# A change to a kernel

A Trainium2 kernel in raw Bass for eight cores. Each change is traced through the code before it is run; then its result is given, and at the end why.

## The inputs

From the reference program:

~~~python
kernel_name = 'mk_seq_postln_d1_jaxref_1024_2c7802'
~~~

The reference program's inputs, by name, type and shape, before any split over the cores:

~~~text
L0_attn_src: float32 [32, 2048, 1024]
L0_attn_ln1_g: float32 [1024]
L0_attn_ln1_b: float32 [1024]
L0_attn_ln2_g: float32 [1024]
L0_attn_ln2_b: float32 [1024]
L0_attn_W1: float32 [1024, 4096]
L0_attn_b1: float32 [4096]
L0_attn_W2: float32 [4096, 1024]
L0_attn_b2: float32 [1024]
L0_ffn_routing_token: float32 [1024]
L0_ffn_gamma_light: float32 [1024]
L0_ffn_w1_light: float32 [1024, 512]
L0_ffn_b1_light: float32 [512]
L0_ffn_w2_light: float32 [512, 1024]
L0_ffn_b2_light: float32 [1024]
L0_ffn_gamma_heavy: float32 [1024]
L0_ffn_w1_heavy: float32 [1024, 4096]
L0_ffn_b1_heavy: float32 [4096]
L0_ffn_w2_heavy: float32 [4096, 1024]
L0_ffn_b2_heavy: float32 [1024]
~~~

## The kernel

This version passes the check below. Parts that the changes do not touch are left out, as marked.

~~~python
import numpy as np
from contextlib import ExitStack
import concourse.bass as bass
import concourse.mybir as mybir
import ml_dtypes
F32 = mybir.dt.float32
F32R = mybir.dt.float32r
BF16 = mybir.dt.bfloat16
I32 = mybir.dt.int32
AF = mybir.ActivationFunctionType
ALU = mybir.AluOpType
AX = mybir.AxisListType
R, S, D, H = 4, 2048, 1024, 16
DFF, LH = 4096, 512
NB_A = R * S // 512
NB_H = R * 1024 // 512
NSTEP = NB_A + NB_H
EPS_LN = 1e-5
SHIFT = 80.0
N_ITERS = 50
FTZ_DN = float(2.0 ** -24)
FTZ_UP = float(2.0 ** 24)
SQRT_D = float(np.sqrt(np.float32(1024.0)))
SBASE = 9376
VW = 65
NW = 8
BIG = float(np.float32(2.0) ** 127 * (2.0 - 2.0 ** -7))
class Sig:
    def __init__(self, nc, es, name, counts):
        self.sem = es.enter_context(nc.semaphore(name))
        self.name = name
        self.n = 0
        self.known = counts["built"]
        self.counts = counts.setdefault(name, {})
    def mark(self, *key, by=1):
        self.n += by
        self.counts[key] = self.n
        return self.sem
    def also(self, *key):
        self.counts[key] = self.n
    def at(self, *key):
        return self.counts[key] if self.known else 1
def attention_units(b):
    first, last = b % 4 == 0, b % 4 == 3
    c = [(0, 0, 3, 0)] + ([] if first else [(-2, 0, 1, 384)])
    e = ([] if first else [(-1, 0, 2, 0)]) + ([] if last else [(4, 2, 2, 256)])
    d = ([] if last else [(5, 3, 1, 0)]) + [(3, 1, 3, 128)]
    return [c, e, [(1, 0, 4, 0)], [(2, 0, 4, 0)], d]
def unit_span(unit):
    return min(c for _, _, _, c in unit), max(c + 128 * n for _, _, n, c in unit)
def p_column(b, kt, q):
    for u, unit in enumerate(attention_units(b)):
        for k, q0, n, c in unit:
            if k == kt and q0 <= q < q0 + n:
                return u, c + (q - q0) * 128
    return None
def mask_span(b, u):
    first, last = b % 4 == 0, b % 4 == 3
    return ((256, 384 if first else 512, 0),
            (256 if first else 128, 256 if last else 384, 256 if first else 128),
            (384, 512, 0),
            (0, 128, 256),
            (128 if last else 0, 256, 256))[u]
def unit_at(k):
    return divmod(k - 4, 5) if 4 <= k < 44 else None
def sums_at(k):
    return divmod(k - 9, 5) if 9 <= k < 49 and (k - 9) % 5 < 4 else None
def hidden_at(k):
    return (k + 16) % 32
def tick_of(f):
    return (f + 16) % 32
OUT_ORDER = ((4, 5, 6, 7, 0, 1, 2, 3), (0, 1, 2, 3, 4, 5, 6, 7))
def routing_plan():
    plan = {}
    for r in range(R):
        s, k = 4 * r + 4, 32
        parts = [p for i in range(N_ITERS) for p in (("u", i), ("m", i), ("a", i))] + [("f", 0), ("t", 0), ("c", 0)]
        if r < R - 1:
            for p in parts:
                plan.setdefault((s, k), []).append((r, *p))
                s, k = (s, k + 1) if k < 63 else (s + 1, 0)
        else:
            for p in parts:
                plan.setdefault((s, k), []).append((r, *p))
                if p[0] != "m":
                    s, k = (s, k + 1) if k < 63 else (s + 1, 32)
    return plan
ROUTE = routing_plan()
def emit(counts):
    nc = bass.Bass("TRN2", target_bir_lowering=False, dynamic_dma_scratch_size=8192)
    es = ExitStack()
    def sig(name):
        return Sig(nc, es, name, counts)
    def din(name, shape):
        return nc.dram_tensor(name, shape, F32, kind="ExternalInput").ap()
    x_in = din("x", [R, S, D]).rearrange("r s d -> (r s) d")
    out_d = nc.dram_tensor("out", [R, S, D], F32, kind="ExternalOutput").ap().rearrange("r s d -> (r s) d")
    W1d, W2d = din("W1", [32 * 128, D]), din("W2", [32 * 128, D])
    w1ld, w2ld = din("w1l", [4 * 128, D]), din("w2l", [4 * 128, D])
    w1hd, w2hd = din("w1h", [32 * 128, D]), din("w2h", [32 * 128, D])
    ln1_g, ln1_b, ln2_g, ln2_b, b2d, rtd = (
        din(n, [D]) for n in ("ln1_g", "ln1_b", "ln2_g", "ln2_b", "b2", "rt"))
    b2ld, b2hd = din("b2l", [1, D]), din("b2h", [1, D])
    b1c_d, b1lc_d, b1hc_d = din("b1c", [128, 32]), din("b1lc", [128, 4]), din("b1hc", [128, 32])
    g1c_d, o1c_d, glc_d, ghc_d = (din(n, [128, 8]) for n in ("g1c", "o1c", "glc", "ghc"))
    def scratch(name, shape, dtype):
        return nc.dram_tensor(name, shape, dtype, kind="Internal").ap()
    W1b, W2b = scratch("W1b", [32 * 128, D], BF16), scratch("W2b", [32 * 128, D], BF16)
    w1lb, w2lb = scratch("w1lb", [4 * 128, D], BF16), scratch("w2lb", [4 * 128, D], BF16)
    w1hb, w2hb = scratch("w1hb", [32 * 128, D], BF16), scratch("w2hb", [32 * 128, D], BF16)
    yn_d = [scratch(f"yn{r}", [S, D], BF16) for r in range(R)]
    z_d = [scratch(f"z{r}", [S, D], F32) for r in range(R)]
    scr_d = scratch("scr", [R, S], F32)
    lst_d = [scratch(f"lst{r}", [S, 1], I32) for r in range(R)]
    kk, qq = np.arange(128)[:, None], np.arange(128)[None, :]
    later = np.where(kk >= qq, np.float32(BIG), np.float32(0.0))
    earlier = np.where(kk <= qq, np.float32(BIG), np.float32(0.0))
    bf = ml_dtypes.bfloat16
    mk_d = nc.inline_tensor(np.concatenate([later, later, earlier, earlier], 1).astype(bf), "mk_c").ap()
    idf_d = nc.inline_tensor(np.eye(128, dtype=np.float32), "idf_c").ap()
    idb_d = nc.inline_tensor(np.eye(128, dtype=np.float32).astype(bf), "idb_c").ap()
    ones_d = nc.inline_tensor(np.ones((128, 128), np.float32), "ones_c").ap()
    sel = np.zeros((2, 256), np.float32)
    sel[0, 0:128] = 1.0
    sel[1, 128:256] = 1.0
    sel_d = nc.inline_tensor(sel.astype(bf), "sel_c").ap()
    tri_d = nc.inline_tensor((qq < kk).astype(bf), "tri_c").ap()
    nsh_d = nc.inline_tensor(np.tile(np.array([[-SHIFT, EPS_LN]], np.float32), (128, 1)), "nsh_c").ap()
    tok_d = nc.inline_tensor((np.arange(16)[None, :] * 128 + np.arange(128)[:, None]).astype(np.int32),
                             "tok_c").ap()
    off = [SBASE]
    def sba(name, shape, dtype, at=None):
        per = int(np.prod(shape[1:])) * mybir.dt.size(dtype)
        if at is None:
            at = off[0]
            off[0] = at + ((per + 31) // 32) * 32
        return nc.alloc_sbuf_tensor_at(name, shape, dtype, offset=at).ap()
    X = sba("X", [128, 12 * D], F32)
    XTA = sba("XTA", [128, 8 * 1024], F32R)
    V = sba("V", [128, 8 * H * VW], BF16)
    P = sba("P", [128, 8 * 2 * 512], BF16)
    l_at = off[0]
    HTL = sba("HTL", [128, 4 * 512], BF16)
    JK = sba("JK", [128, 1024], BF16, at=l_at)
    XT = sba("XT", [128, 8 * 512], BF16)
    h_at = off[0]
    HT = sba("HT", [128, 32 * 512], BF16)
    XS = sba("XS", [128, 4 * D], F32, at=h_at)
    YT = sba("YT", [128, 8 * 512], BF16, at=h_at + 8 * 1024)
    W = sba("W", [128, NW * 1024], BF16)
    G1, O1, G2, O2, RT = (sba(n, [128, D], F32) for n in ("G1", "O1", "G2", "O2", "RT"))
    NBF = sba("NBF", [128, 4 * D], BF16)
    TMP = sba("TMP", [128, 256], F32)
    B2X = sba("B2X", [128, D], F32, at=h_at)
    RB = sba("RB", [128, 1024], F32)
    IDF, IDB = sba("IDF", [128, 128], F32), sba("IDB", [128, 128], BF16)
    ONES = sba("ONES", [128, 128], F32)
    SEL = sba("SEL", [2, 256], BF16)
    B2T = sba("B2T", [2, D], BF16)
    MK = sba("MK", [128, 512], BF16)
    TRI = sba("TRI", [128, 128], BF16)
    TOK = sba("TOK", [128, 16], I32)
    NSH = sba("NSH", [128, 2], F32)
    B1C, B1HC, B1LC = sba("B1C", [128, 32], F32), sba("B1HC", [128, 32], F32), sba("B1LC", [128, 4], F32)
    G1C, O1C, GLC, GHC = (sba(n, [128, 8], F32) for n in ("G1C", "O1C", "GLC", "GHC"))
    SC = sba("SC", [128, R * 16], F32)
    U16, R16 = sba("U16", [128, 16], F32), sba("R16", [128, 16], F32)
    EX = sba("EX", [128, 16], F32)
    SUM, LNS, AC = sba("SUM", [128, 1], F32), sba("LNS", [128, 1], F32), sba("AC", [128, 1], F32)
    GP = sba("GP", [128, 16 * 5], F32)
    RNK, RNKI = sba("RNK", [128, 16], F32), sba("RNKI", [128, 16], I32)
    IDX, IDXG = sba("IDX", [128, R * 8], I32), sba("IDXG", [128, R * 8], I32)
    FL2 = sba("FL2", [16, 128], F32)
    RSC = sba("RSC", [128, 8], F32)
    BNS, AGG, RS, NBI = {}, {}, {}, {}
    for kind in ("ln1", "ln2", "ln3", "ln4"):
        BNS[kind] = sba("BNS" + kind, [128, 4 * 12], F32)
        AGG[kind] = sba("AGG" + kind, [128, 8], F32)
        RS[kind] = sba("RS" + kind, [128, 4], F32)
        NBI[kind] = sba("NBI" + kind, [128, 4], F32)
    N2, SC2, BI2 = sba("N2", [128, 4], F32), sba("SC2", [128, 4], F32), sba("BI2", [128, 4], F32)
    assert off[0] <= 229344, f"sbuf layout overflow: {off[0]}"
    PS = es.enter_context(nc.psum_tensor("ps", [128, 8, 512], F32))
    d_first, d_const, d_b2x, d_rows = sig("d_first"), sig("d_const"), sig("d_b2x"), sig("d_rows")
    d_w1c = [sig(f"d_w1c{i}") for i in range(8)]
    d_w2c = [sig(f"d_w2c{i}") for i in range(8)]
    d_wlc, d_whc = sig("d_wlc"), sig("d_whc")
    d_w = [sig(f"d_w{i}") for i in range(NW)]
    d_x = [sig(f"d_x{i}") for i in range(12)]
    d_xs, d_xa, d_yn, d_z, d_out, d_yg, d_os = (
        [sig(f"{n}{i}") for i in range(4)] for n in ("d_xs", "d_xa", "d_yn", "d_z", "d_out", "d_yg", "d_os"))
    d_zg = [sig(f"d_zg{i}") for i in range(8)]
    d_score, d_rb, d_lst, d_idx = sig("d_score"), sig("d_rb"), sig("d_lst"), sig("d_idx")
    landings = (d_first, d_const, d_b2x, d_rows, *d_w1c, *d_w2c, d_wlc, d_whc, *d_w, *d_x, *d_xs, *d_xa, *d_yn, *d_z,
                *d_out, *d_yg, *d_zg, *d_os, d_score, d_rb, d_lst, d_idx)
    totals = counts.setdefault("totals", {})
    p_s, p_pv, p_h, p_y, p_lh, p_ly, p_t, p_r = (
        sig(n) for n in ("p_s", "p_pv", "p_h", "p_y", "p_lh", "p_ly", "p_t", "p_r"))
    v_add, v_sub, v_x1, v_y2 = (sig(n) for n in ("v_add", "v_sub", "v_x1", "v_y2"))
    v_set, v_mask, v_rcp, v_tmp, v_relu, v_y, v_z, v_bn, v_ag, v_ln, v_t, v_dot, v_rt, v_rank = (
        sig(n) for n in ("v_set", "v_mask", "v_rcp", "v_tmp", "v_relu", "v_y", "v_z", "v_bn", "v_ag", "v_ln",
                         "v_t", "v_dot", "v_rt", "v_rank"))
    s_exp, s_act, s_lg, s_nb, s_ap, s_rs, s_rt, s_v = (
        sig(n) for n in ("s_exp", "s_act", "s_lg", "s_nb", "s_ap", "s_rs", "s_rt", "s_v"))
    g_set = sig("g_set")
    freed = counts.setdefault("freed", {})
    users = [None] * 8
    sems = {s.name: s.sem for s in (v_tmp, v_relu, v_y, v_z, v_t, v_rt, s_exp, s_act, s_lg, s_rt)}
    def take(te, key, *banks):
        for i in banks:
            if users[i] in freed and (i == banks[0] or users[i] != users[banks[0]]):
                name, n = freed[users[i]]
                te.wait_ge(sems[name], n)
            users[i] = key
    def release(s, *key):
        freed[key] = (s.name, s.n)
    wseq = []
    for s in range(NSTEP):
        for k in range(32):
            wseq.append(("h", s, k))
            if k == 22 and 1 <= s <= NB_A:
                wseq += [("lh", s - 1, f) for f in range(4)]
        if 1 <= s <= NB_A:
            wseq += [("lo", s - 1, dh, f2) for dh in range(2) for f2 in range(2)]
        wseq += [("y", s, dh, 2 * fb + j) for dh in range(2) for fb in OUT_ORDER[dh] for j in range(2)]
    wpos = {key: n for n, key in enumerate(wseq)}
    def w_tile(key):
        n = wpos[key] % NW
        return W[:, n * 1024:(n + 1) * 1024]
    def w_wait(te, key):
        n = wpos[key]
        te.wait_ge(d_w[n % NW].sem, d_w[n % NW].at(n))
    def xslot(b, i):
        return (4 * b + i) % 12
    def xtile(b, i, c0=0, c1=D):
        return X[:, xslot(b, i) * D + c0:xslot(b, i) * D + c1]
    def x0_tiles(b):
        return [g for g in range(4 * b + 2, 4 * b + 6) if 0 <= g < R * 16]
    def x0_source(b, g, ds):
        c = ds * 128
        return X[:, (g % 12) * D + c:(g % 12) * D + c + 128] if b < 2 else \
            XS[:, (g - 4 * b - 2) * D + c:(g - 4 * b - 2) * D + c + 128]
    def light(s):
        return s - 1 if 1 <= s <= NB_A else None
    def fill_ticks(s):
        out = {}
        if light(s) is not None:
            out.update({17 + f: ("y", s - 1, f) for f in range(4)})
        if s + 1 < NSTEP:
            out.update({57 + f: ("x1", s + 1, f) for f in range(4)})
        if s + 1 < NB_A:
            out.update({2 + 2 * f: ("x0", s + 1, f) for f in range(8)})
        return out
    def rank_ticks(s):
        if s == 20:
            return {**{4 + t: (3, t, 0) for t in range(16)}, **{36 + t: (3, t, 1) for t in range(16)}}
        if 8 <= s <= 17 and s % 4 < 2:
            return {36 + t: (s // 4 - 2, t, s % 4) for t in range(16)}
        return {}
    def out_groups(k):
        return [(g // 32, (g % 32) // 4, g % 4) for g in (2 * (k - 32), 2 * (k - 32) + 1)]
    def sync_program(se):
        for g in range(12):
            se.dma_start(out=X[:, g * D:(g + 1) * D], in_=x_in[g * 128:(g + 1) * 128, :]).then_inc(
                d_x[g].mark(g // 4, by=16), 16)
            if g == 0:
                for dst, src in ((IDF, idf_d), (NSH, nsh_d), (MK, mk_d)):
                    se.dma_start(out=dst[:], in_=src).then_inc(d_first.mark("all", by=16), 16)
            if g == 5:
                for dst, src in ((IDB, idb_d), (ONES, ones_d), (SEL, sel_d), (TRI, tri_d), (TOK, tok_d),
                                 (B1C, b1c_d), (B1HC, b1hc_d), (B1LC, b1lc_d), (G1C, g1c_d), (O1C, o1c_d),
                                 (GLC, glc_d), (GHC, ghc_d)):
                    se.dma_start(out=dst[:], in_=src).then_inc(d_const.mark("small", by=16), 16)
        for dst, src in ((G1, ln1_g), (O1, ln1_b), (G2, ln2_g), (O2, ln2_b), (RT, rtd), (B2X, b2d)):
            se.dma_start(out=dst[:], in_=src.partition_broadcast(128)).then_inc(d_b2x.mark("all", by=16), 16)
        for s in range(NSTEP):
            sync_step(se, s)
        for i in landings:
            se.wait_ge(i.sem, totals.get(i.name, 1))
    def sync_weight(se, key):
        n = wpos[key]
        if n >= NW:
            old = wseq[n - NW]
            if old[0] == "h":
                se.wait_ge(p_h.sem, p_h.at(old[1], old[2]))
            elif old[0] == "lh":
                se.wait_ge(p_lh.sem, p_lh.at(old[1], old[2]))
            elif old[0] == "lo":
                se.wait_ge(p_ly.sem, p_ly.at(old[1], old[2], "w", old[3]))
            else:
                se.wait_ge(p_y.sem, p_y.at(old[1], old[2], "w", old[3]))
        if key[0] == "h":
            s, k = key[1:]
            f = hidden_at(k)
            src = (W1b if s < NB_A else w1hb)[f * 128:(f + 1) * 128, :]
            if s == 0 and f % 4 == 0:
                se.wait_ge(d_w1c[f // 4].sem, d_w1c[f // 4].at("all"))
            if s == NB_A and k == 0:
                se.wait_ge(d_whc.sem, d_whc.at(15))
        elif key[0] == "lh":
            if key[1] == 0 and key[2] == 0:
                se.wait_ge(d_wlc.sem, d_wlc.at("all"))
# ... lines 303 to 313 left out
    def sync_scores(se, r):
        se.wait_ge(v_rt.sem, v_rt.at(r, "c"))
        se.dma_start(out=scr_d[r].rearrange("(a b) -> a b", b=128), in_=FL2[:]).then_inc(
            d_score.mark(r, by=16), 16)
    def sync_rank_half(se, r, h):
        if h == 0:
            se.wait_ge(d_score.sem, d_score.at(r))
            if r:
                se.wait_ge(v_rank.sem, v_rank.at(r - 1, 15, 1))
        else:
            se.wait_ge(v_rank.sem, v_rank.at(r, 15, 0))
        se.dma_start(out=RB[:], in_=scr_d[r, h * 1024:(h + 1) * 1024].partition_broadcast(128)).then_inc(
            d_rb.mark(r, h, by=16), 16)
# ... lines 327 to 381 left out
    def gpsimd_cast(ge, dst, src, n, sg, key):
        ge.dma_start(out=dst[n * 512:(n + 1) * 512, :], in_=src[n * 512:(n + 1) * 512, :]).then_inc(
            sg.mark(key, by=16), 16)
    def gpsimd_program(ge):
        for n in (4, 5, 6, 7, 0, 1, 2, 3):
            gpsimd_cast(ge, W1b, W1d, n, d_w1c[n], "all")
        ge.dma_start(out=B2T[0:1, :], in_=b2ld).then_inc(d_rows.mark("rows", by=16), 16)
        ge.dma_start(out=B2T[1:2, :], in_=b2hd).then_inc(d_rows.mark("rows", by=16), 16)
        for n in (2, 3, 0, 1, 6, 7, 4, 5):
            gpsimd_cast(ge, W2b, W2d, n, d_w2c[n], "all")
        gpsimd_cast(ge, w1lb, w1ld, 0, d_wlc, "a")
        gpsimd_cast(ge, w2lb, w2ld, 0, d_wlc, "all")
        for s in range(NSTEP):
            gpsimd_step(ge, s)
        gpsimd_scatter(ge, NSTEP - 1)
    def gpsimd_scatter(ge, s):
        for i in range(4):
            r, k = (s - NB_A) // 2, 4 * ((s - NB_A) % 2) + i
            ge.wait_ge(g_set.sem, g_set.at("idx", r))
            ge.wait_ge(d_out[i].sem, d_out[i].at(NB_A - 1))
            ge.wait_ge(s_ap.sem, s_ap.at("ln4", s, i))
            ge.indirect_dma_start(
                out=out_d, out_offset=bass.IndirectOffsetOnAxis(ap=IDXG[:, r * 8 + k:r * 8 + k + 1], axis=0),
                in_=xtile(s, i), in_offset=None).then_inc(d_os[i].mark(s, by=16), 16)
# ... lines 406 to 458 left out
    forders = [0]
    def t_bank():
        return 7
    def f_bank():
        forders[0] += 1
        return forders[0] % 4
    banks = counts.setdefault("banks", {})
    def tensor_fill(te, kind, b, f):
        bk = t_bank()
        key = (kind, b, f)
        banks[key] = bk
        if kind == "x0":
            tiles = x0_tiles(b)
            if f == 0:
                for g in tiles:
                    if b < 2:
                        te.wait_ge(d_x[g % 12].sem, d_x[g % 12].at(g // 4))
                    else:
                        te.wait_ge(d_xs[g - 4 * b - 2].sem, d_xs[g - 4 * b - 2].at(b))
            take(te, key, bk)
            for g in tiles:
                c = x0_column(b, g)
                i = te.transpose(PS[:, bk, c:c + 128], x0_source(b, g, f), IDF[:])
        else:
            if f == 0:
                for i in range(4):
# ... lines 485 to 488 left out
                    else:
                        te.wait_ge(d_yg[i].sem, d_yg[i].at(b))
            take(te, key, bk)
            pb = PS[:, bk, :].bitcast(BF16)
            for j in range(8):
                d2, i = divmod(j, 4)
# ... lines 495 to 498 left out
    def x0_column(b, g):
        return sorted(x0_tiles(b), key=lambda t: t % 8).index(g) * 128
    def s_bank(b, p, u):
        return (4, 0, 2)[(p * 5 + u) % 3] if b == 0 else 4
    def tensor_unit(te, b, p, u):
        b0 = s_bank(b, p, u)
        unit = attention_units(b)[u]
        if u == 0:
            te.wait_ge(v_t.sem, v_t.at("x0", b, p))
        take(te, ("s", b, p, u), b0, b0 + 1)
        for kt, q0, nq, c in unit:
            ks = (4 * b + kt) % 8
            qs = (4 * b + q0) % 8
            for h in range(2):
                i = te.matmul(PS[:, b0 + h, c:c + nq * 128],
                              XTA[h * 64:h * 64 + 64, p * 1024 + ks * 128:p * 1024 + ks * 128 + 128],
                              XTA[h * 64:h * 64 + 64, p * 1024 + qs * 128:p * 1024 + (qs + nq) * 128],
                              start=True, stop=True, tile_position=(h * 64, 0))
        i.then_inc(p_s.mark(b, p, u), 1)
    def key_tiles(b, q):
        return [kt for kt in range(q - 2, q + 3) if p_column(b, kt, q) is not None]
    def tensor_pv(te, b, p, q):
        half = q // 2
        if q % 2 == 0:
            take(te, ("o", b, p, half), 6)
        if q == 0:
            te.wait_ge(v_mask.sem, v_mask.at(b, p, 3))
            if p == 0:
                te.wait_ge(v_set.sem, v_set.at("ones"))
                te.wait_ge(s_v.sem, s_v.at(x0_tiles(b)[-1]))
        elif q == 1:
            te.wait_ge(v_mask.sem, v_mask.at(b, p, 4))
        for h in range(2):
            kts = key_tiles(b, q)
            for kt in kts:
                u, c = p_column(b, kt, q)
                at = ((p * 5 + u) % 8) * 1024 + h * 512 + c
                v0 = ((4 * b + kt) % 8) * H * VW + (2 * p + h) * VW
                o0 = ((q % 2) * 2 + h) * VW
                i = te.matmul(PS[:, 6, o0:o0 + VW], P[:, at:at + 128], V[:, v0:v0 + VW],
                              start=(kt == kts[0]), stop=(kt == kts[-1]))
        if q % 2:
            i.then_inc(p_pv.mark(b, p, half), 1)
    def tensor_att(te, b, k):
        if sums_at(k):
            tensor_pv(te, b, *sums_at(k))
        if unit_at(k):
            tensor_unit(te, b, *unit_at(k))
    def tensor_hidden(te, s, k):
        bk = f_bank()
        banks["h", s, k] = bk
        w_wait(te, ("h", s, k))
        if k == 0:
            te.wait_ge(v_t.sem, v_t.at("x1", s, 3))
        take(te, ("h", s, k), bk)
        wt = w_tile(("h", s, k))
        for ds in range(8):
            i = te.matmul(PS[:, bk, :], wt[:, ds * 128:ds * 128 + 128], XT[:, ds * 512:ds * 512 + 512],
                          start=(ds == 0), stop=(ds == 7))
        i.then_inc(p_h.mark(s, k), 1)
    def tensor_out(te, s, dh, n, tt):
        key = ("y", s, dh, tt)
        fb = OUT_ORDER[dh][n]
        if n == 0:
            banks[key] = f_bank()
            take(te, key, banks[key])
        bk = banks[key]
        if tt == 0:
            w_wait(te, ("y", s, dh, 2 * fb))
            w_wait(te, ("y", s, dh, 2 * fb + 1))
            if dh == 0:
                te.wait_ge(s_act.sem, s_act.at(s, tick_of(4 * fb + 3)))
                if s < NB_A:
                    te.wait_ge(v_relu.sem, v_relu.at(s, tick_of(4 * fb + 2)))
        if n == 0 and s >= NB_A:
            te.matmul(PS[:, bk, :], SEL[0:2, 128:256], B2T[0:2, dh * 512:dh * 512 + 512], start=True, stop=False)
        for fs in range(4 * fb, 4 * fb + 4):
            wt = w_tile(("y", s, dh, fs // 2))
            i = te.matmul(PS[:, bk, :], HT[:, fs * 512 + tt * 128:fs * 512 + tt * 128 + 128],
                          wt[:, (fs % 2) * 512:(fs % 2) * 512 + 512],
                          start=(n == 0 and fs == 4 * fb and s < NB_A), stop=(n == 7 and fs == 4 * fb + 3))
            if tt == 3 and fs % 2:
                i.then_inc(p_y.mark(s, dh, "w", fs // 2), 1)
                if n == 7 and fs == 4 * fb + 3:
                    p_y.also(s, dh, 3)
        if n == 7 and tt < 3:
            i.then_inc(p_y.mark(s, dh, tt), 1)
    def tensor_light_hidden(te, b):
        te.wait_ge(v_t.sem, v_t.at("y", b, 3))
        for f in range(4):
            bk = f_bank()
            banks["lh", b, f] = bk
            w_wait(te, ("lh", b, f))
            take(te, ("lh", b, f), bk)
            wt = w_tile(("lh", b, f))
            for ds in range(8):
                i = te.matmul(PS[:, bk, :], wt[:, ds * 128:ds * 128 + 128], YT[:, ds * 512:ds * 512 + 512],
                              start=(ds == 0), stop=(ds == 7))
            i.then_inc(p_lh.mark(b, f), 1)
    def tensor_light_out(te, b):
        te.wait_ge(s_lg.sem, s_lg.at(b, 3))
        te.wait_ge(d_rows.sem, d_rows.at("rows"))
        for dh in range(2):
            w_wait(te, ("lo", b, dh, 0))
            w_wait(te, ("lo", b, dh, 1))
            for tt in range(4):
                bk = f_bank()
                banks["ly", b, dh, tt] = bk
                take(te, ("ly", b, dh, tt), bk)
                te.matmul(PS[:, bk, :], SEL[0:2, 0:128], B2T[0:2, dh * 512:dh * 512 + 512], start=True, stop=False)
                for fs in range(4):
                    wt = w_tile(("lo", b, dh, fs // 2))
                    i = te.matmul(PS[:, bk, :], HTL[:, fs * 512 + tt * 128:fs * 512 + tt * 128 + 128],
                                  wt[:, (fs % 2) * 512:(fs % 2) * 512 + 512], start=False, stop=(fs == 3))
                    if tt == 3 and fs % 2:
                        i.then_inc(p_ly.mark(b, dh, "w", fs // 2), 1)
                        if fs == 3:
                            p_ly.also(b, dh, 3)
                if tt < 3:
                    i.then_inc(p_ly.mark(b, dh, tt), 1)
    def tensor_route(te, s, k):
        for r, part, i in ROUTE.get((s, k), ()):
            if part == "m":
                te.wait_ge(s_rt.sem, s_rt.at(r, i, "exp"))
                bk = t_bank()
                banks["lse", r, i] = bk
                take(te, ("lse", r, i), bk)
                te.matmul(PS[:, bk, 0:1], ONES[:], SUM[:], start=True, stop=True).then_inc(p_r.mark(r, i), 1)
            elif part == "c":
                te.wait_ge(v_rt.sem, v_rt.at(r, "ftz"))
                bk = t_bank()
                banks["flat", r] = bk
                take(te, ("flat", r), bk)
                te.transpose(PS[0:16, bk, 0:128], R16[:], IDF[:]).then_inc(p_r.mark(r, "flat"), 1)
    def tensor_program(te):
        te.wait_ge(d_first.sem, d_first.at("all"))
        for b in (-1, 0):
            for f in range(8):
                tensor_fill(te, "x0", b, f)
        for k in range(64):
            tensor_att(te, 0, k)
        te.wait_ge(d_const.sem, d_const.at("small"))
        for f in range(4):
            tensor_fill(te, "x1", 0, f)
        for s in range(NSTEP):
            ticks = fill_ticks(s)
            for k in range(64):
                if k < 32:
                    tensor_hidden(te, s, k)
                else:
                    for dh, n, tt in out_groups(k):
                        tensor_out(te, s, dh, n, tt)
                if s + 1 < NB_A:
                    tensor_att(te, s + 1, k)
                if k in ticks:
                    tensor_fill(te, *ticks[k])
                tensor_route(te, s, k)
                if light(s) is not None:
                    if k == 22:
                        tensor_light_hidden(te, s - 1)
                    if k == 31:
                        tensor_light_out(te, s - 1)
    def vector_fill(ve, kind, b, f):
        ve.wait_ge(p_t.sem, p_t.at(kind, b, f))
        bk = banks.get((kind, b, f), 6)
        if kind == "x0":
            tiles = sorted(x0_tiles(b), key=lambda t: t % 8)
            dst = XTA.rearrange("p (d s c) -> p d s c", s=8, c=128)[:, f]
            runs = []
            for g in tiles:
                if runs and runs[-1][-1] == g % 8 - 1:
                    runs[-1].append(g % 8)
                else:
                    runs.append([g % 8])
            c = 0
            for run in runs:
                i = ve.tensor_copy(dst[:, run[0]:run[-1] + 1, :],
                                   PS[:, bk, c:c + 128 * len(run)].rearrange("p (s c) -> p s c", c=128))
                c += 128 * len(run)
            i.then_inc(v_t.mark(kind, b, f), 1)
        else:
            pb = PS[:, bk, :].bitcast(BF16)
            for d2 in range(2):
                ds = 2 * f + d2
                src = pb[:, d2 * 512:d2 * 512 + 512]
                if kind == "y":
                    i = ve.tensor_scalar(YT[:, ds * 512:ds * 512 + 512], src, GLC[:, ds:ds + 1], None, ALU.mult)
                elif b < NB_A:
                    i = ve.tensor_scalar(XT[:, ds * 512:ds * 512 + 512], src, G1C[:, ds:ds + 1],
                                         O1C[:, ds:ds + 1], ALU.mult, ALU.add)
                else:
                    i = ve.tensor_scalar(XT[:, ds * 512:ds * 512 + 512], src, GHC[:, ds:ds + 1], None, ALU.mult)
            i.then_inc(v_t.mark(kind, b, f), 1)
        release(v_t, kind, b, f)
    def vector_mask(ve, b, p, u):
        c0, c1, m0 = mask_span(b, u)
        ve.wait_ge(s_exp.sem, s_exp.at(b, p, u))
        at = ((p * 5 + u) % 8) * 1024
        pv = P[:, at:at + 1024].rearrange("p (h c) -> p h c", c=512)[:, :, c0:c1]
        ve.tensor_tensor(pv, pv, MK[:, m0:m0 + c1 - c0].unsqueeze(1).to_broadcast([128, 2, c1 - c0]),
                         ALU.min).then_inc(v_mask.mark(b, p, u), 1)
    def vector_evac(ve, b, p, half):
        ve.wait_ge(p_pv.sem, p_pv.at(b, p, half))
        o = PS[:, 6, 0:4 * VW].rearrange("p (a e) -> p a e", e=VW)
        rsc = RSC[:, half * 4:half * 4 + 4]
        ve.reciprocal(rsc, o[:, :, 64:65].squeeze(2)).then_inc(v_rcp.mark(b, p, half), 1)
        ve.wait_ge(v_rcp.sem, v_rcp.at(b, p, half))
        if p or half:
            ve.wait_ge(v_add.sem, v_add.at(b, *((p, 0) if half else (p - 1, 1))))
        elif b:
            ve.wait_ge(v_add.sem, v_add.at(b - 1, 7, 1))
        ve.tensor_tensor(TMP[:].rearrange("p (a d) -> p a d", d=64), o[:, :, 0:64],
                         rsc.unsqueeze(2).to_broadcast([128, 4, 64]), ALU.mult).then_inc(v_tmp.mark(b, p, half), 1)
        release(v_tmp, "o", b, p, half)
        if p == 0:
            for i in (2 * half, 2 * half + 1):
                ve.wait_ge(d_x[xslot(b, i)].sem, d_x[xslot(b, i)].at(b))
        ve.wait_ge(v_tmp.sem, v_tmp.at(b, p, half))
        sl = xslot(b, 2 * half)
        xs = X.rearrange("p (s c) -> p s c", c=D)[:, sl:sl + 2, p * 128:(p + 1) * 128]
        ve.tensor_tensor(xs, xs, TMP[:].rearrange("p (q c) -> p q c", c=128), ALU.add).then_inc(
            v_add.mark(b, p, half), 1)
    def vector_att(ve, b, k):
        if sums_at(k) and sums_at(k)[1] % 2:
            p, q = sums_at(k)
            vector_evac(ve, b, p, q // 2)
        if unit_at(k - 1):
            vector_mask(ve, b, *unit_at(k - 1))
    def vector_affine(ve, kind, b, i, part):
        x = xtile(b, i)
        gain, offset = (G1, O1) if kind == "ln1" else (G2, O2)
        if part == 0:
            ve.scalar_tensor_tensor(x, x, AGG[kind][:, 2 * i:2 * i + 1], gain[:], ALU.subtract,
                                    ALU.mult).then_inc(v_sub.mark(kind, b, i), 1)
        else:
            ve.wait_ge(v_sub.sem, v_sub.at(kind, b, i))
            ve.scalar_tensor_tensor(x, x, RS[kind][:, i:i + 1], offset[:], ALU.mult, ALU.add).then_inc(
                (v_x1 if kind == "ln1" else v_y2).mark(b, i), 1)
    def vector_bn(ve, kind, b, i, half):
        ve.bn_stats(out=BNS[kind][:, i * 12 + half * 6:i * 12 + half * 6 + 6],
                    in_=xtile(b, i, half * 512, half * 512 + 512)).then_inc(v_bn.mark(kind, b, i, half), 1)
    def vector_aggr(ve, kind, b, i):
        ve.wait_ge(v_bn.sem, v_bn.at(kind, b, i, 1))
        ve.bn_aggr(out=AGG[kind][:, 2 * i:2 * i + 2],
                   in_=BNS[kind][:, i * 12:i * 12 + 12].rearrange("p (c s) -> p c s", s=6)).then_inc(
            v_ag.mark(kind, b, i), 1)
# ... lines 745 to 760 left out
    def vector_scale3(ve, b):
        ve.wait_ge(s_rs.sem, s_rs.at("norm", b))
        ve.scalar_tensor_tensor(SC2[:], N2[:], SQRT_D, RS["ln3"][:], ALU.mult, ALU.mult).then_inc(
            v_ln.mark("ln3", b, "sc2"), 1)
        ve.scalar_tensor_tensor(BI2[:], N2[:], SQRT_D, NBI["ln3"][:], ALU.mult, ALU.mult).then_inc(
            v_ln.mark("ln3", b, "bi2"), 1)
    def vector_y(ve, s, dh, tt):
        ve.wait_ge(p_y.sem, p_y.at(s, dh, tt))
        if dh == 0:
            if s < NB_A:
                ve.wait_ge(v_x1.sem, v_x1.at(s, tt))
            else:
                ve.wait_ge(d_zg[s % 2 * 4 + tt].sem, d_zg[s % 2 * 4 + tt].at(s))
        x = xtile(s, tt, dh * 512, dh * 512 + 512)
        ve.tensor_tensor(x, PS[:, banks.get(("y", s, dh, tt), 0), :], x, ALU.add).then_inc(v_y.mark(s, dh, tt), 1)
        release(v_y, "y", s, dh, tt)
    def vector_route(ve, s, k):
        for r, part, i in ROUTE.get((s, k), ()):
            sc = SC[:, r * 16:r * 16 + 16]
            if part in ("u", "f"):
# ... lines 781 to 783 left out
                else:
                    n = i if part == "u" else N_ITERS
                    ve.wait_ge(v_rt.sem, v_rt.at(r, n - 1, "a"))
                    ve.tensor_scalar(U16[:], sc, AC[:, 0:1], 0.0, ALU.add, ALU.min).then_inc(
                        v_rt.mark(r, n, "u"), 1)
            elif part == "a":
                ve.wait_ge(s_rt.sem, s_rt.at(r, i, "ln"))
                if i == 0:
                    j = ve.tensor_scalar(AC[:], LNS[:], -0.1, None, ALU.mult)
                else:
                    j = ve.scalar_tensor_tensor(AC[:], LNS[:], -0.1, AC[:], ALU.mult, ALU.add)
                j.then_inc(v_rt.mark(r, i, "a"), 1)
            elif part == "t":
# ... lines 797 to 799 left out
            elif part == "c":
                ve.wait_ge(p_r.sem, p_r.at(r, "flat"))
                ve.tensor_copy(FL2[:], PS[0:16, banks.get(("flat", r), 6), 0:128]).then_inc(v_rt.mark(r, "c"), 1)
                release(v_rt, "flat", r)
    junk = []
# ... lines 805 to 832 left out
    def vector_rank_end(ve, r):
        ve.wait_ge(v_rank.sem, v_rank.at(r, 15, 1))
        ve.reduce_sum(RNK[:], GP[:].rearrange("p (a b) -> p a b", b=5), axis=AX.X).then_inc(v_rank.mark(r, "sum"), 1)
        ve.wait_ge(v_rank.sem, v_rank.at(r, "sum"))
        if r:
            ve.wait_ge(d_lst.sem, d_lst.at(r - 1))
        ve.tensor_copy(RNKI[:], RNK[:]).then_inc(v_rank.mark(r, "int"), 1)
# ... lines 840 to 859 left out
    def vector_ln1(ve, b, i):
        if i == 0:
            ve.wait_ge(v_add.sem, v_add.at(b, 7, 1))
        vector_bn(ve, "ln1", b, i, 0)
        vector_bn(ve, "ln1", b, i, 1)
        vector_aggr(ve, "ln1", b, i)
    def vector_step(ve, s):
# ... lines 867 to 872 left out
        for k in range(64):
            if k < 32 and s < NB_A and k % 2 == 0:
                f = hidden_at(k)
                ve.wait_ge(p_h.sem, p_h.at(s, k))
                ve.tensor_scalar(HT[:, f * 512:(f + 1) * 512], PS[:, banks.get(("h", s, k), 0), :], B1C[:, f:f + 1],
                                 0.0, ALU.add, ALU.max).then_inc(v_relu.mark(s, k), 1)
                release(v_relu, "h", s, k)
# ... lines 880 to 884 left out
            if lb is not None:
# ... lines 886 to 902 left out
                if k == 31:
                    for dh in range(2):
                        for tt in range(4):
                            ve.wait_ge(p_ly.sem, p_ly.at(lb, dh, tt))
                            x = xtile(lb, tt, dh * 512, dh * 512 + 512)
                            ve.tensor_tensor(x, PS[:, banks.get(("ly", lb, dh, tt), 0), :], x, ALU.add).then_inc(
                                v_z.mark(lb, dh, tt), 1)
                            release(v_z, "ly", lb, dh, tt)
# ... lines 911 to 935 left out
                        vector_y(ve, s, dh, tt)
                        if dh == 1:
                            ve.wait_ge(v_y.sem, v_y.at(s, 1, tt))
                            vector_bn(ve, last, s, tt, 1)
                            vector_aggr(ve, last, s, tt)
                if 56 <= k < 60:
                    if k == 56:
                        ve.wait_ge(v_y.sem, v_y.at(s, 0, 3))
                    vector_bn(ve, last, s, k - 56, 0)
    def vector_dot(ve, b, i):
        ve.wait_ge(s_ap.sem, s_ap.at("ln3", b, i))
        r, t = b // 4, 4 * (b % 4) + i
        if junk:
            ve.wait_ge(junk[0].sem, junk[1])
        ve.scalar_tensor_tensor(JK[:], xtile(b, i), 1.0, RT[:], ALU.mult, ALU.mult,
                                accum_out=SC[:, r * 16 + t:r * 16 + t + 1]).then_inc(v_dot.mark(b, i), 1)
        junk[:] = v_dot, v_dot.n
    def scalar_unit(sa, b, p, u):
        sa.wait_ge(p_s.sem, p_s.at(b, p, u))
        n = p * 5 + u
        if n >= 8:
            sa.wait_ge(p_pv.sem, p_pv.at(b, (n - 8) // 5, 1))
        b0 = s_bank(b, p, u)
        c0, c1 = unit_span(attention_units(b)[u])
        pv = P[:, (n % 8) * 1024:(n % 8) * 1024 + 1024].rearrange("p (h c) -> p h c", c=512)
        sa.activation(pv[:, :, c0:c1], PS[:, b0:b0 + 2, c0:c1], AF.Exp, bias=NSH[:, 0:1],
                      scale=1.0).then_inc(s_exp.mark(b, p, u), 1)
        release(s_exp, "s", b, p, u)
    def scalar_v(sa, b, g):
        if b < 2:
            sa.wait_ge(d_x[g % 12].sem, d_x[g % 12].at(g // 4))
            src = X[:, (g % 12) * D:(g % 12) * D + D]
        else:
            i = g - 4 * b - 2
            sa.wait_ge(d_xs[i].sem, d_xs[i].at(b))
            src = XS[:, i * D:i * D + D]
        if b >= 1:
            sa.wait_ge(p_pv.sem, p_pv.at(b - 1, 7, 1))
        dst = V[:, (g % 8) * H * VW:(g % 8 + 1) * H * VW].rearrange("p (h e) -> p h e", e=VW)
        sa.activation(dst[:, :, 0:64], src.rearrange("p (h d) -> p h d", d=64), AF.Identity).then_inc(
            s_v.mark(g), 1)
    def scalar_apply(sa, kind, b, i):
        x = xtile(b, i)
        sa.activation(x, x, AF.Identity, bias=NBI[kind][:, i:i + 1], scale=RS[kind][:, i:i + 1]).then_inc(
            s_ap.mark(kind, b, i), 1)
    def scalar_rstd(sa, kind, b, prev):
        rs = RS[kind]
        sa.wait_ge(v_ag.sem, v_ag.at(kind, b, 3))
        if prev is not None and kind == "ln1":
            sa.wait_ge(v_x1.sem, v_x1.at(prev, 3))
        elif prev is not None and kind == "ln2":
            sa.wait_ge(v_y2.sem, v_y2.at(prev, 3))
        elif prev is not None:
            sa.wait_ge(v_ln.sem, v_ln.at(kind, prev, *(("bi2",) if kind == "ln3" else ())))
        sa.activation(rs[:], AGG[kind][:, 1:8:2], AF.Ln, bias=NSH[:, 1:2], scale=1.0).then_inc(
            s_rs.mark(kind, b, "log"), 1)
        sa.wait_ge(s_rs.sem, s_rs.at(kind, b, "log"))
        sa.activation(rs[:], rs[:], AF.Exp, bias=0.0, scale=-0.5).then_inc(s_rs.mark(kind, b), 1)
    def scalar_norm(sa, b):
        sa.wait_ge(v_ln.sem, v_ln.at("ln3", b, "n"))
        sa.activation(N2[:], N2[:], AF.Ln).then_inc(s_rs.mark("norm", b, "log"), 1)
        sa.wait_ge(s_rs.sem, s_rs.at("norm", b, "log"))
        sa.activation(N2[:], N2[:], AF.Exp, bias=0.0, scale=-0.5).then_inc(s_rs.mark("norm", b), 1)
    def scalar_ln1(sa, b, i):
        if i == 0:
            sa.wait_ge(v_ln.sem, v_ln.at("ln1", b))
            if b >= 2:
                sa.wait_ge(p_t.sem, p_t.at("y", b - 2, 3))
            elif b == 1:
                sa.wait_ge(p_t.sem, p_t.at("x1", 0, 3))
        if b >= 2:
            sa.wait_ge(d_yn[i].sem, d_yn[i].at(b - 2))
        sa.activation(NBF[:, i * D:(i + 1) * D], xtile(b, i), AF.Identity, bias=NBI["ln1"][:, i:i + 1],
                      scale=RS["ln1"][:, i:i + 1]).then_inc(s_nb.mark("ln1", b, i), 1)
    def scalar_ln3(sa, b, i):
        if i == 0:
            sa.wait_ge(v_ln.sem, v_ln.at("ln3", b, "bi2"))
            sa.wait_ge(p_t.sem, p_t.at("x1", b + 1, 3))
        sa.activation(NBF[:, i * D:(i + 1) * D], xtile(b, i), AF.Identity, bias=BI2[:, i:i + 1],
                      scale=SC2[:, i:i + 1]).then_inc(s_nb.mark("ln3", b, i), 1)
        scalar_apply(sa, "ln3", b, i)
    def scalar_ln4(sa, b, i):
        if i == 0:
            sa.wait_ge(v_ln.sem, v_ln.at("ln4", b))
        if b < NB_A:
            sa.wait_ge(d_z[i].sem, d_z[i].at(b))
        scalar_apply(sa, "ln4", b, i)
    def scalar_route(sa, s, k):
        for r, part, i in ROUTE.get((s, k), ()):
            if part == "u":
                sa.wait_ge(v_rt.sem, v_rt.at(r, i, "u"))
                sa.activation(EX[:], U16[:], AF.Exp, bias=0.0, scale=10.0, accum_out=SUM[:]).then_inc(
                    s_rt.mark(r, i, "exp"), 1)
            elif part == "m":
                sa.wait_ge(p_r.sem, p_r.at(r, i))
                sa.activation(LNS[:], PS[:, banks.get(("lse", r, i), 6), 0:1], AF.Ln, bias=0.0,
                              scale=0.125).then_inc(s_rt.mark(r, i, "ln"), 1)
                release(s_rt, "lse", r, i)
            elif part == "f":
                sa.wait_ge(v_rt.sem, v_rt.at(r, N_ITERS, "u"))
                sa.activation(R16[:], U16[:], AF.Exp, bias=0.0, scale=10.0).then_inc(s_rt.mark(r, "score"), 1)
    def scalar_program(sa):
        for g in (*x0_tiles(-1), *x0_tiles(0)):
            scalar_v(sa, 0, g)
        sa.wait_ge(d_first.sem, d_first.at("all"))
        for k in range(64):
            if unit_at(k):
                scalar_unit(sa, 0, *unit_at(k))
        sa.wait_ge(d_const.sem, d_const.at("small"))
        scalar_rstd(sa, "ln1", 0, None)
        for i in range(4):
            scalar_ln1(sa, 0, i)
        for s in range(NSTEP):
            scalar_step(sa, s)
        scalar_rstd(sa, "ln4", NSTEP - 1, NSTEP - 2)
        for i in range(4):
            scalar_ln4(sa, NSTEP - 1, i)
    def scalar_step(sa, s):
        lb = light(s)
        if lb is not None:
            scalar_rstd(sa, "ln2", lb, lb - 1 if lb else None)
        elif s > NB_A:
            scalar_rstd(sa, "ln4", s - 1, s - 2)
        for k in range(64):
            f = hidden_at(k)
            if k < 32 and (s >= NB_A or k % 2):
                sa.wait_ge(p_h.sem, p_h.at(s, k))
                sa.activation(HT[:, f * 512:(f + 1) * 512], PS[:, banks.get(("h", s, k), 0), :],
                              AF.Relu if s < NB_A else AF.Gelu, bias=(B1C if s < NB_A else B1HC)[:, f:f + 1],
                              scale=1.0).then_inc(s_act.mark(s, k), 1)
                release(s_act, "h", s, k)
            if s + 1 < NB_A:
                if unit_at(k):
                    scalar_unit(sa, s + 1, *unit_at(k))
                if 3 <= k < 7 and k - 3 < len(x0_tiles(s + 1)):
                    scalar_v(sa, s + 1, x0_tiles(s + 1)[k - 3])
            scalar_route(sa, s, k)
            if s - 1 >= NB_A and 1 <= k < 5:
                scalar_ln4(sa, s - 1, k - 1)
            if lb is not None:
                if k == 8:
                    scalar_rstd(sa, "ln3", lb, lb - 1 if lb else None)
                if k == 9:
                    scalar_norm(sa, lb)
                if 11 <= k < 15:
                    scalar_ln3(sa, lb, k - 11)
                if k == 22:
                    for n in range(4):
                        sa.wait_ge(p_lh.sem, p_lh.at(lb, n))
                        sa.activation(HTL[:, n * 512:(n + 1) * 512], PS[:, banks.get(("lh", lb, n), 0), :], AF.Gelu,
                                      bias=B1LC[:, n:n + 1], scale=1.0).then_inc(s_lg.mark(lb, n), 1)
                        release(s_lg, "lh", lb, n)
                if k == 37:
                    scalar_rstd(sa, "ln4", lb, lb - 1 if lb else None)
                if 39 <= k < 43:
                    scalar_ln4(sa, lb, k - 39)
            if s + 1 < NB_A:
                if k == 52:
                    scalar_rstd(sa, "ln1", s + 1, s)
                if 53 <= k < 57:
                    scalar_ln1(sa, s + 1, k - 53)
    with nc.Block() as block:
        block.gpsimd(gpsimd_program)
        block.tensor(tensor_program)
        block.vector(vector_program)
        block.scalar(scalar_program)
        block.sync(sync_program)
    totals.update((s.name, s.n) for s in landings)
    es.close()
    return nc
def build():
    counts = {"built": False}
    emit(counts)
    counts["built"] = True
    return emit(counts)
_N_CORES = 8
def _hidden_tiles(w):
    n = w.shape[1] // 128
    return np.ascontiguousarray(w.reshape(8, 128, n, 128).transpose(2, 1, 0, 3).reshape(n * 128, 1024))
def _out_tiles(w):
    n = w.shape[0] // 256
    return np.ascontiguousarray(w.reshape(n, 2, 128, 2, 512).transpose(3, 0, 2, 1, 4).reshape(n * 256, 1024))
def _columns(v):
    return np.ascontiguousarray(v.reshape(-1, 128).T)
def kernel(**inputs):
    from concourse.bass_utils import run_bass_kernel_spmd
    def a(name):
        return np.ascontiguousarray(np.asarray(inputs[name], dtype=np.float32))
    x = a("L0_attn_src")
    w = {"W1": _hidden_tiles(a("L0_attn_W1")), "W2": _out_tiles(a("L0_attn_W2")),
         "w1l": _hidden_tiles(a("L0_ffn_w1_light")), "w2l": _out_tiles(a("L0_ffn_w2_light")),
# ... lines 1127 to 1142 left out
    return out.astype(np.float32, copy=False)
~~~

## The check

Each version is built for the chip and then run in the instruction-level simulator with its race detector on. The run must end, and the outputs must be finite and agree with the reference within bounds. A version can fail by a data race, a semaphore race, a deadlock, NaN or inf, wrong values, a read of memory that it has not written, or a refusal by the build. The simulator fills memory that was never written with NaN and refuses most reads of bytes that still belong to an earlier tile.

## Change 1, to the kernel above

~~~diff
--- before.py
+++ after.py
@@ -74,7 +74,9 @@
     plan = {}
     for r in range(R):
         s, k = 4 * r + 4, 32
-        parts = [p for i in range(N_ITERS) for p in (("u", i), ("m", i), ("a", i))] + [("f", 0), ("t", 0), ("c", 0)]
+        four = r < R - 1
+        parts = [p for i in range(N_ITERS) for p in (("u", i), *([("-", i)] if four else []), ("m", i), ("a", i))]
+        parts += [("f", 0), ("t", 0), ("c", 0)]
         if r < R - 1:
             for p in parts:
                 plan.setdefault((s, k), []).append((r, *p))
@@ -204,7 +206,7 @@
         sig(n) for n in ("s_exp", "s_act", "s_lg", "s_nb", "s_ap", "s_rs", "s_rt", "s_v"))
     g_set = sig("g_set")
     freed = counts.setdefault("freed", {})
-    users = [None] * 8
+    users = [None] * 9
     sems = {s.name: s.sem for s in (v_tmp, v_relu, v_y, v_z, v_t, v_rt, s_exp, s_act, s_lg, s_rt)}
     def take(te, key, *banks):
         for i in banks:
@@ -620,10 +622,8 @@
         for r, part, i in ROUTE.get((s, k), ()):
             if part == "m":
                 te.wait_ge(s_rt.sem, s_rt.at(r, i, "exp"))
-                bk = t_bank()
-                banks["lse", r, i] = bk
-                take(te, ("lse", r, i), bk)
-                te.matmul(PS[:, bk, 0:1], ONES[:], SUM[:], start=True, stop=True).then_inc(p_r.mark(r, i), 1)
+                take(te, ("lse", r, i), 8)
+                te.matmul(PS[:, 6, 511:512], ONES[:], SUM[:], start=True, stop=True).then_inc(p_r.mark(r, i), 1)
             elif part == "c":
                 te.wait_ge(v_rt.sem, v_rt.at(r, "ftz"))
                 bk = t_bank()
@@ -1028,7 +1028,7 @@
                     s_rt.mark(r, i, "exp"), 1)
             elif part == "m":
                 sa.wait_ge(p_r.sem, p_r.at(r, i))
-                sa.activation(LNS[:], PS[:, banks.get(("lse", r, i), 6), 0:1], AF.Ln, bias=0.0,
+                sa.activation(LNS[:], PS[:, 6, 511:512], AF.Ln, bias=0.0,
                               scale=0.125).then_inc(s_rt.mark(r, i, "ln"), 1)
                 release(s_rt, "lse", r, i)
             elif part == "f":
~~~

### Trace

1. The hunks, in order.
- `routing_plan`: for r < 3 each iteration becomes four parts, `u`, `-`, `m`, `a`; for r = 3 it stays at three. No engine matches the part `-` in printed code.
- `users = [None] * 9`: a ninth, virtual entry for `take`.
- `tensor_route`, part `m`: the log-sum matmul moves from column 0 of bank 7 (`t_bank()` returns 7) to column 511 of bank 6, and its `take` uses key 8; `banks["lse", r, i]` is no longer written.
- `scalar_route`, part `m`: the Ln reads `PS[:, 6, 511:512]`.

2. Schedule length. For r < 3, parts = 50·4 + 3 = 203, one per tick, from (4r+4, 32). Formerly 153. Ticks from (4,32): 32 remain in step 4, then 64 in each of 5 and 6 (160), and 43 in step 7: the last part, `c`, falls at (7,42). For r=1 it is (11,42); r=2 starts at (12,32) and ends at (15,42). The next router starts at (4r+8, 32), that is (8,32), after (7,42), so U16, AC, SUM, EX and R16 are not shared by two routers at once. r=3 starts at (16,32) and is unchanged.

3. Does the ranking still follow the scores? `rank_ticks` for r=0 gives s=8 and 9 (`8 <= s <= 17 and s % 4 < 2`, r = s//4 − 2), ticks 36 to 51. Scores for r=0 are now ready at (7,42), formerly at step 6, tick 56 (32+64=96, 153−96=57 ticks, last at k=56). `sync_scores` and `sync_rank_half` wait on `v_rt.at(r,"c")` and `d_score`. The call place of `sync_scores` lies in `sync_step`, which is left out. If it were issued in step 6 or early in step 7 on the sync queue, the queue would block on v_rt "c" until (7,42) while weights are also loaded by that queue. Whether that place is early is not printed. Should the call be after tick 42 of step 7 or in step 8, the queue would have no cycle. The kernel's rank for r=0 starts at (8,36), so a call between the two is possible.

4. Does a tick in routing depend on the position of `f`, `t`, `c`? In `vector_route`, `u` with i ≥ 1 waits on `v_rt.at(r, n-1, "a")`, and for i = 0 the lines are left out. `scalar_route` `f` waits for `v_rt (r,50,"u")`, vector's own `f` entry marks that. These come from one ROUTE, so all engines shift together. The signal counts come from a first emission, so they follow. `unit` `-` falls through `if/elif` in tensor and scalar; in vector the printed branches are `in ("u","f")`, `"a"`, `"t"`, `"c"`, and lines 797-799 lie under `t`. No branch is a bare else.

5. What does the virtual slot guard? `take(te, ("lse", r, i), 8)`: `users[8]` holds the previous lse key; if it is in `freed`, the tensor engine waits on s_rt at the previous `ln`. In the first emission `release` follows in program order of scalar; `freed` is kept in `counts` and is filled for the second. `users` is a fresh list per emission. So consecutive lse matmuls are ordered; also by s_rt "exp" of iteration i, which on ScalarE comes after `ln` of i−1. The condition `i == banks[0]` holds. No index error with nine entries.

6. Bank 6's other users. `tensor_pv` writes `PS[:, 6, o0:o0 + VW]`, with o0 max 3·65=195, so columns 0 to 259. Column 511 is disjoint in bytes. Bank 6 is otherwise used by s_bank? For b=0 banks (4,0,2) and b0+1 reach at most 5; for b>0 banks 4 and 5. f_bank yields 0 to 3. t_bank is 7. So bank 6 holds only the pv groups and now lse.

7. Accumulation bits. The lse matmul has `start=True`, which, as the Trainium skill's PSUM page states, clears has_written over the entire 2 KiB bank in the written quadrants. Can it fall inside an open pv group? In `tensor_pv` each (q, h) group is started with `start=(kt == kts[0])` and ended at `kts[-1]` in one call; the lse matmul is issued by `tensor_route` after `tensor_att`, so between calls. No group in bank 6 is open then. q even finished columns stay as data, since only bits are cleared, and q odd starts its own groups. Data survive.

8. Bank conflict. The same page says two different engines that access one bank and quadrant at once collide, at different columns as well. Bank 6's accesses: TensorE pv writes, VectorE `vector_evac` reads of `o = PS[:, 6, 0:4 * VW]`, and now the TensorE lse write and the ScalarE Ln read. Is the lse write ordered after the evac? Its take uses key 8, so it no longer looks at `users[6]`. Its only wait is `s_rt.at(r, i, "exp")`, plus s_rt "ln" of the previous. Tick parity must then be considered.

9. Ticks with numbers. For r=0, position j: `u` j=4i, `-` 4i+1, `m` 4i+2, `a` 4i+3, at tick k=(32+j) mod 64. As 32 and 64 are multiples of 4, `m` always lies on k ≡ 2 mod 4. Attention pv: `sums_at(k)` = divmod(k−9,5) with q odd at (k−9)%5 = 1 or 3, so k = 10+5p and 12+5p. Take m at k=34: (34−9)=25, divmod (5,0): pv q=0, p=5, issued in the same tick before the route. The preceding pv half 1 of p=4 ended at k=32. `take(("o",5,0),6)` waited for v_tmp(4,1), the evac of that half, before q=0. So the write at 34 comes after the evac of p=4 half 1: closed for that tick. Next m at 38: 29, (5,4): no pv; the last pv was k=37 (q=3), which marked p_pv half 1. `vector_evac` for (5,1) starts when p_pv arrives and reads bank 6 in reciprocal and multiply, at vector's tick 37. At k=38 tensor runs `tensor_unit` if unit_at(38) = divmod(34,5) = (6,4), then the lse matmul. Does anything order that after v_tmp(5,1)?

10. Test the possible links. The lse at 38 waits on s_rt "exp" of the iteration with `u` at k=36. ScalarE's exp waits on v_rt "u", which VectorE issues at its tick 36. Whether before or after `vector_att` within a tick is unprinted, yet tick 37's evac is later than tick 36 either way. So exp shows nothing about tick 37. tensor_unit at k=38 takes banks 4 and 5, waiting s_exp of unit (6,3) at k=37; `scalar_unit` for (6,3), n=33, waits p_pv (25//5=5) half 1 — that is p_pv(5,1), issued by TensorE, not the evac. So ScalarE's chain gives no v_tmp(5,1). The group k<32/≥32 out matmuls: `tensor_out` at k=38 takes banks of f_bank on wraps only; n = (12 mod 32)//4 = 3, no take. No wait on tick-37 VectorE work.

11. A second path, for s in the range: attention of s+1 runs while s+1 < NB_A = 16, so r=0 at step 4 has pv for block 5. The route matmul at (4,38) therefore writes bank 6, column 511, all four quadrants, while VectorE may be reading bank 6 for evac (5,1). The evac reads also need no column overlap to collide. The ScalarE Ln read at 38 then runs likewise, unordered against VectorE's reads and against the pv write of (6, q=0) at k=39, which waits only v_tmp(5,1).

12. Does the Ln read collide with the later pv? At k=39 pv q=0 of p=6 waits `v_mask.at(b,6,3)`: unit (6,3) at k=37, masked by VectorE at its tick 38, after scalar's exp at 37. ScalarE's Ln is at its tick 38, later than the exp at 37, so no edge from Ln to the pv write. Nothing in the printed lines orders it. Other hits recur: m at 42, pv q=3 at k=42 itself ((33) = (6,3)) is issued immediately before the lse matmul, so TensorE's lse follows straight after the p_pv increment that starts VectorE's read. That is the plainest case.

13. Does the check see it? The race detector, with a bank conflict counted as a data race, works on missing order. Byte ranges are disjoint, so a detector limited to bytes would see nothing; the printed forecast classes name PSUM bank conflict. The passing code's `take` guards every whole bank, and the change evades it through the virtual slot 8.

14. Weighing. Step 7's values remain right, step 2 and step 5 close; step 3 leaves the unseen `sync_scores` position as a lesser deadlock risk. The fault met first is the unordered sharing of bank 6 among TensorE, VectorE and ScalarE from step 4 on, at (4,42) for certain in code order. The forecast is a data race in the form of a PSUM bank conflict.

Verdict before the run: it fails with a data race (chance of passing: 20 in 100).

### Result

The version failed with a data race.

~~~text
PsumBankConflict: PSUM bank conflict (core 0): Activation READ(ps) and the earlier PE WRITE(ps) both use PSUM bank 6, partitions 0-31, and nothing orders them: the earlier instruction is PE instruction #5441 and engine Activation is only synchronized with PE instructions through #5423.
Prior Instruction I-7757 :  PE Matmult out=[dt.float32@ps_set+3267:[[4096, 128], [1, 65]]] in=[dt.bfloat16@V_45_set+7995:[[8320, 128], [1, 65]], dt.bfloat16@P_46_set+5760:[[8192, 128], [1, 128]]] start_tensor_calc=False stop_tensor_calc=True tile_size=(128, 128) tile_position=(0, 0)  update:S[p_pv]++1
Current Instruction I-38906 : ACT Activation out=[dt.float32@LNS_84_set:[[1, 128], [1, 1]]] in=[dt.float32@ps_set+3583:[[4096, 128], [1, 1]], 0, 0.125, 0] func=ActivationFunctionType.Ln  update:S[s_rt]++1
~~~

## Trying a fix

Steps 11 and 12 found this missing order. Offset 3267 is bank 6, column 195, and #5441 is pv q=1 of p=5 at tick 35, after the lse matmul at 34. Every pv must wait for the Ln, and an lse after a closed half for its evac.

~~~diff
--- before.py
+++ after.py
@@ -524,4 +524,5 @@
         if q % 2 == 0:
             take(te, ("o", b, p, half), 6)
+        take(te, ("o", b, p, half) if q % 2 else None, 8)
         if q == 0:
             te.wait_ge(v_mask.sem, v_mask.at(b, p, 3))
~~~

Entry 8 now makes each pv wait for an outstanding Ln, and the lse matmul wait for `v_tmp` after an odd q. After an even q it holds None, so the lse does not wait for an evac whose pv is still unissued. The new risk is a cycle: the lse at a tick waits for VectorE's evac of that tick, whose neighbours are left out. The place of `sync_scores` is also unseen. The printed orders show no cycle. Chance of passing: 72 in 100.

The patched version passed the check.

The run confirms that the check finds no unordered access and no cycle; the patched version was not run on a chip. The patch cures the fault: each pv waits for an outstanding Ln, and an lse matmul after an odd q waits for `v_tmp`. Bank 6 and the four-tick plan stay. It gives up the overlap of a pv with the Ln. An even q that follows an odd one with no lse matmul in between repeats a wait that it already has. The printed lines show no other place to mend.

## Why change 1 failed

The PSUM page of the Trainium skill makes a TensorE write and a ScalarE read of one bank and quadrant collide at disjoint columns too, so a chip would be harmed whenever the two overlap (not run). Before the change the lse column lay in bank 7, and `take(te, ("lse", r, i), bk)` entered it in that bank's own entry, so the next user waited for the Ln's `s_rt`. After it, `tensor_pv` takes only entry 6 and the lse matmul only entry 8, so a pv issued while the Ln may still be reading bank 6 has no wait on `s_rt`.

The trace in hindsight. The forecast was right, and its cause is the real one. Steps 8 and 12 decided it: the lse take "no longer looks at `users[6]`", and there is "no edge from Ln to the pv write".

Step 14: the place "at (4,42) for certain" is not the first; the reported pair is likely the Ln of (4,34) with the pv of p=5, q=1 at tick 35. Step 9 looked at tick 34 but tested only the evac.

Step 12: "issued immediately before the lse matmul" is false; `tensor_att` issues unit (7,3), two matmuls, in between.

Step 11: "which waits only v_tmp(5,1)" is false; `tensor_pv` with q=0 also waits on `v_mask.at(b, p, 3)`, as step 12 says.

Step 13: "the printed forecast classes name PSUM bank conflict" has no support; the check's list names only a data race. The doubt in that step is settled: disjoint columns were reported. Step 3's deadlock doubt rested on the left-out `sync_step`; the patched version keeps the four-tick plan and passed, so it is settled for the check.

To carry over. When a small PSUM result moves into a bank that another producer uses, check that any two accesses by different engines to the same bank and quadrant are ordered: the new write after the earlier reads, and later accesses after the new read. Two users that go through `take` must meet in one common entry, whichever it is, or wait in some other way; disjoint columns do not help.
